# A change to a kernel

A Trainium2 kernel in raw Bass. Each change is traced through the code before it is run; then its result is given, and at the end why.

## The inputs

From the reference program:

~~~python
kernel_name = 'mk_vit_tower_d1_tok_img768_r4_4915f4'
~~~

The reference program's inputs, by name, type and shape:

~~~text
x: float32 [4, 3, 64, 64]
L0_tok_W0: float32 [64, 48]
L0_tok_b0: float32 [64]
L0_tok_W1: float32 [64, 192]
L0_tok_b1: float32 [64]
L0_tok_W2: float32 [64, 768]
L0_tok_b2: float32 [64]
L0_tok_Wf: float32 [192, 192]
L0_tok_bf: float32 [192]
L0_tok_idx0: int32 [4096]
L0_tok_idx1: int32 [1024]
L0_tok_idx2: int32 [256]
L0_attn_W_qkv: float32 [2304, 192]
L0_attn_W_out: float32 [192, 768]
L0_ffn_Wr: float32 [192, 8]
L0_ffn_w1: float32 [8, 192, 768]
L0_ffn_w3: float32 [8, 192, 768]
L0_ffn_w2: float32 [8, 768, 192]
L0_ffn_s1: float32 [192, 768]
L0_ffn_s3: float32 [192, 768]
L0_ffn_s2: float32 [768, 192]
~~~

## The kernel

This version passes the check below. Parts that the changes do not touch are left out, as marked.

~~~python
from contextlib import ExitStack
import numpy as np
import concourse.bass as bass
from concourse import mybir
ALU = mybir.AluOpType
ACT = mybir.ActivationFunctionType
AX = mybir.AxisListType
F32 = mybir.dt.float32
F32R = mybir.dt.float32r
I32 = mybir.dt.int32
P = 128
B = 4
CH = 3
GP = 16
EMB = 64
N1, C1 = 1024, 12
N2, C2 = 256, 48
X12 = 8 * B * C1 + 2 * B * C2
TOK = 256
N = B * TOK
NT = N // P
D = 192
KC = 2
TAIL = D - P
DW = P + 2 * TAIL
PLANES = 3
HEADS = 12
DH = 64
INNER = HEADS * DH
PAIRS = HEADS // 2
AHEAD = PAIRS // 2
LOGIT_GAIN = 8.0
EXPERTS = 8
FF = 768
FM = FF // P
CAP = 320
CT = (P, P, CAP - 2 * P)
SLOTS = EXPERTS * CAP
DROPPED = 8192.0
SHARED_CHUNK = 512
EW = 32 + EXPERTS
RSQRT_START = float(0x5F3759DF)
RW = DW + 2
INIT_ROWS = 5
TRASH = N
LN_EPS = 1e-5
W13 = 2 * FF
def vit_tower(nc, ins, out):
    with ExitStack() as ctx:
        def sem(name):
            return ctx.enter_context(nc.semaphore(name))
        def sb(name, shape, dt=F32, where=ctx):
            return where.enter_context(nc.sbuf_tensor(name, shape, dt))
        slots_in = nc.dram_tensor("slots_in", [SLOTS, RW], F32, kind="Internal").ap()
        bank = ctx.enter_context(nc.psum_tensor("bank", [P, 8, 512], F32))
# ... lines 56 to 77 left out
        mv2 = sb("mv2", [P, NT, 2])
        early = ExitStack()
        wq = sb("wq", [P, PLANES, 3 * INNER], F32R, early)
        wo = sb("wo", [P, PAIRS, D], F32, early)
        negmax = sb("negmax", [P, 3, 2], F32, early)
        rowsum = sb("rowsum", [P, 3, 2], F32, early)
        rinv = sb("rinv", [P, 3, 2], F32, early)
        tok = ExitStack()
        idx0 = sb("idx0_s", [P, 2 * GP], I32, tok)
# ... lines 87 to 102 left out
        bcat = sb("bcat", [P, 2], F32, tok)
        wft = sb("wft", [P, 2, D], F32, tok)
        x0t = sb("x0t", [GP * CH, 2, B, P], F32, tok)
        x1t = sb("x1t", [96, 2, B, 64], F32, tok)
        x2t = sb("x2t", [96, 8, B, 16], F32, tok)
        o1s = sb("o1s", [P, 2, EMB], F32, tok)
        o2s = sb("o2s", [EMB, EMB], F32, tok)
        cat_a = sb("cat_a", [P, 2, B, P], F32, tok)
        cat_b = sb("cat_b", [EMB + 1, 2, B, P], F32, tok)
        tok.close()
        xn = sb("xn", [P, 2, DW], F32, early)
        xt_hi = sb("xt_hi", [P, KC, TOK], F32R, early)
        xt_lo = sb("xt_lo", [P, KC, TOK], F32R, early)
        qs = sb("qs", [P, AHEAD, 2, TOK], F32R, early)
        ks = sb("ks", [P, AHEAD, 2, TOK], F32R, early)
        v = sb("v", [P, 2, INNER], F32, early)
        prob = sb("prob", [P, 3, 2, TOK], F32, early)
        prob_t = sb("prob_t", [P, 2, 2, TOK], F32, early)
        ot = sb("ot", [P, PAIRS, TOK], F32, early)
        early.close()
        late = ctx.enter_context(ExitStack())
        xs = sb("xs", [P, 2, NT, RW], F32, late)
        x2_hi = sb("x2_hi", [P, KC, N], F32R, late)
        hs = sb("hs", [P, FM, N], F32, late)
        gate = sb("gate", [P, 2, 512], F32, late)
        rk = sb("rk", [P, 2, NT, 4], F32, late)
        slot = sb("slot", [P, 2, NT], I32, late)
        base = sb("base", [P, 2, NT], F32, late)
        oh = sb("oh", [P, 2, NT, EW], F32, late)
        score = sb("score", [P, NT, EW], F32, late)
        big = [sb(f"rt{i}", [P, NT, EXPERTS], F32, late) for i in range(5)]
        sml = [sb(f"rs{i}", [P, NT], F32, late) for i in range(8)]
        ranking = ExitStack()
        oh_t = sb("oh_t", [P, 2, N], F32R, ranking)
        sc_t = sb("sc_t", [P, N], F32R, ranking)
        cmp = sb("cmp", [P, 2, N + P], F32, ranking)
        ranking.close()
        he = sb("he", [P, FM, CAP], F32, late)
        xd = sb("xd", [P, 2, 3, RW], F32, late)
        wn = sb("wn", [P, 2, 3, 2], F32, late)
        xd_hi = sb("xd_hi", [P, KC, CAP], F32R, late)
        xd_lo = sb("xd_lo", [P, KC, CAP], F32R, late)
        ye = sb("ye", [P, 2, 3, D], F32, late)
        consts_in = sem("consts_in")
        idx_in = sem("idx_in")
        wqkv_in = sem("wqkv_in")
        wo_in = sem("wo_in")
        wr_in = sem("wr_in")
        w2s_in = sem("w2s_in")
        idx12_in, x12_in = sem("idx12_in"), sem("x12_in")
        g0_in = [sem("g0_in_half0"), sem("g0_in_half1")]
        first_raw_in = [sem("first_raw_in_0"), sem("first_raw_in_1")]
        raw_in = [sem("raw_in_0"), sem("raw_in_1")]
        first_w2e_in = sem("first_w2e_in")
        w2e_in = [sem("w2e_in_0"), sem("w2e_in_1")]
        xd_in = [sem("xd_in_0"), sem("xd_in_1")]
        empty_ready = sem("empty_ready")
        slots_empty = sem("slots_empty")
        scattered = sem("scattered")
        out_base = sem("out_base")
        trash_zeroed = sem("trash_zeroed")
        added = [sem("added_0"), sem("added_1")]
        x12_split = sem("x12_split")
        picks = sem("picks")
        picked = sem("picked")
        picked_copied = sem("picked_copied")
# ... lines 169 to 177 left out
        xn_ready = sem("xn_ready")
        xt_done = sem("xt_done")
        xt_hi_ready = sem("xt_hi_ready")
        xt_lo_ready = sem("xt_lo_ready")
        proj_done = sem("proj_done")
        q_hi_ready = sem("q_hi_ready")
        k_hi_ready = sem("k_hi_ready")
        q_ready = sem("q_ready")
        k_ready = sem("k_ready")
        vproj_done = sem("vproj_done")
        v_ready = sem("v_ready")
        scores_done = [sem("scores_done_even"), sem("scores_done_odd")]
        max_ready = sem("max_ready")
        exp_done = sem("exp_done")
        norm_done = sem("norm_done")
        pt_done = sem("pt_done")
        pt_ready = sem("pt_ready")
        pv_done = sem("pv_done")
        o_ready = sem("o_ready")
        oproj_done = sem("oproj_done")
        resid_done = sem("resid_done")
        pool_hi = sem("pool_hi")
        pool_lo = sem("pool_lo")
        reg_waited = sem("reg_waited")
        raw_split = sem("raw_split")
        xn2_ready = sem("xn2_ready")
        xs1_ready = sem("xs1_ready")
        x2t_done = sem("x2t_done")
        x2_hi_ready = sem("x2_hi_ready")
        x2_lo_ready = sem("x2_lo_ready")
        wr_split = sem("wr_split")
        logits_done = sem("logits_done")
        lsh_ready = sem("lsh_ready")
        ex_ready = sem("ex_ready")
        topk_ready = sem("topk_ready")
        late_zeroed = sem("late_zeroed")
        sct_done = sem("sct_done")
# ... lines 215 to 230 left out
        STEPS = ["t2", "o2", "i2_0", "i2_1", "t1", "o1", "t0_0", "a_0", "t0_1a", "a_1a", "t0_1b", "a_1b"]
        STEP = {s: i + 1 for i, s in enumerate(STEPS)}
        FUSED_AT = (((2, 0), (2, 1), (3, 0), (3, 1)), ((6, 0), (1, 0), (3, 0), (3, 1)))
        NPRE = 6
        X2_BANK = (6, 7, 6, 1)
        MSTEPS = [(c, m) for c in range(N // SHARED_CHUNK) for m in range(FM)]
        GROUPS = [(k, g) for k in range(2) for g in range(NT // 4)]
        block = ctx.enter_context(nc.Block())
        @block.sync
        def _(sp):
# ... lines 241 to 250 left out
            sp.dma_start(raw_qkv, ins["wqkv"]).then_inc(wqkv_in, 16)
            sp.dma_start(wo[:], ins["wo"]).then_inc(wo_in, 16)
            sp.wait_ge(scattered, 16 * 2 * NT)
            def load_slots(e, par):
                full = slots_in[bass.ds(e * CAP, 2 * P), :].rearrange("(t p) d -> p t d", p=P)
                sp.dma_start(xd[:, par, 0:2, :], full).then_inc(xd_in[par], 16)
                sp.dma_start(xd[0:CT[2], par, 2, :], slots_in[bass.ds(e * CAP + 2 * P, CT[2]), :]).then_inc(xd_in[par], 16)
            def load_up(e, par):
                sp.wait_ge(raw_split, e + 2)
                sp.dma_start(raw[:, 1 - par], ins["w13"][bass.ds(e + 2, 1)].rearrange("o p c -> (o p) c")).then_inc(raw_in[1 - par], 16)
            def load_down(e, par):
                sp.wait_ge(ye_done, 3 * e + 3)
                sp.dma_start(w2e[:, par], ins["w2"][bass.ds(e + 2, 1)].rearrange("o p m d -> (o p) m d")).then_inc(w2e_in[par], 16)
# ... lines 264 to 284 left out
        def _(pool):
# ... lines 286 to 292 left out
            def split(n, dst):
                src = raw[:, n % 2]
                pool.wait_ge(first_raw_in[n % 2], 16 if n < 2 else 16 * (1 + 2 * KC))
                nc.gpsimd.tensor_scalar(dst[:, 0:2].rearrange("p c n -> p (c n)"), src, 1.0, 0.0, ALU.mult, ALU.add).then_inc(pool_hi, 1)
                pool.wait_ge(pool_hi, n + 1)
                nc.gpsimd.tensor_tensor(dst[:, 2], src[:, 0:W13], dst[:, 0].bitcast(F32), ALU.subtract).then_inc(pool_lo, 1)
                pool.wait_ge(pool_lo, n + 1)
                nc.gpsimd.tensor_tensor(dst[TAIL:P, 1], src[TAIL:P, W13:2 * W13], dst[TAIL:P, 1].bitcast(F32), ALU.subtract).then_inc(raw_split, 1)
                pool.wait_ge(raw_split, n + 1)
            pool.wait_ge(g0_in[0], 16 * GP)
# ... lines 303 to 335 left out
            def add_rows(e, par, before=None):
                if before is not None:
                    pool.wait_ge(added[1 - par], before)
                for s, rows in enumerate(CT):
                    pool.wait_ge(ye_copied, 3 * e + s + 1)
                    pool.sem_inc(reg_waited, 1)
                    nc.gpsimd.indirect_dma_start(out=out, out_offset=bass.IndirectOffsetOnAxis(ap=wn[0:rows, par, s, 1:2].bitcast(I32), axis=0),
                                                 in_=ye[0:rows, par, s, :], in_offset=None,
                                                 compute_op=ALU.add).then_inc(added[par], 16)
            def next_hi(e, par, landed):
                pool.wait_ge(raw_in[1 - par], 16 * landed)
                pool.wait_ge(gu_done, len(MSTEPS) + FM * e + FM)
                pool.sem_inc(reg_waited, 1)
                nc.gpsimd.tensor_scalar(we[:, par, 0:2].rearrange("p c n -> p (c n)"), raw[:, 1 - par], 1.0, 0.0, ALU.mult, ALU.add).then_inc(pool_hi, 1)
# ... lines 350 to 364 left out
        def _(pe):
            mm = nc.tensor.matmul
            def product(dst, w, x_hi, x_lo):
                mm(dst, w[:, 2], x_hi[:, 0], start=True, stop=False)
                mm(dst, w[:, 0], x_lo[:, 0], start=False, stop=False)
                mm(dst, w[:, 1], x_lo[:, 1], start=False, stop=False)
                mm(dst, w[:, 1], x_hi[:, 1], start=False, stop=False)
                return mm(dst, w[:, 0], x_hi[:, 0], start=False, stop=True)
            def product_by_token(dst, x_hi, x_lo, w):
                mm(dst, x_hi[:, 0], w[:, 2], start=True, stop=False)
                mm(dst, x_lo[:, 0], w[:, 0], start=False, stop=False)
                mm(dst, x_lo[:, 1], w[:, 1], start=False, stop=False)
                mm(dst, x_hi[:, 1], w[:, 1], start=False, stop=False)
                return mm(dst, x_hi[:, 0], w[:, 0], start=False, stop=True)
# ... lines 379 to 403 left out
            for half in range(2):
                mm(bank[0:EMB, 6 + half, :], o2s[:], i2m[:, half], start=True, stop=True).then_inc(pe_tok, 1)
            pe.wait_ge(picks, 2)
            for half in range(2):
# ... lines 408 to 431 left out
            def turn_half(half, first, end):
                for b in range(first, end):
                    t = nc.tensor.transpose(bank[0:GP * CH, half, b * P:(b + 1) * P], s0[:, half, b], ident[:])
                t.then_inc(pe_tok, 1)
            def level_0(half, first, end, turned_half):
                pe.wait_ge(tok_copied, STEP[turned_half])
                mm(bank[0:EMB, 4 + half, first * P:end * P], w0t[:], x0t[:, half, first:end].rearrange("p b t -> p (b t)"),
                   start=True, stop=True).then_inc(pe_tok, 1)
            def fuse(half, images):
                for b in images:
                    bk, place = FUSED_AT[half][b]
                    dst = bank[:, bk, place * D:(place + 1) * D]
                    mm(dst, cat_a[:, half, b], wft[:, 0], start=True, stop=False)
                    t = mm(dst, cat_b[:, half, b], wft[0:EMB + 1, 1], start=False, stop=True)
                t.then_inc(fused, 1)
# ... lines 447 to 459 left out
            def turn_x(b):
                pe.wait_ge(xn_ready, b + 1)
                for c in range(KC):
                    for half in range(2):
                        t = nc.tensor.transpose(bank[:, 6, c * TOK + half * P:c * TOK + (half + 1) * P],
                                                xn[:, half, c * P:(c + 1) * P], ident[:])
                t.then_inc(xt_done, 1)
            def project(col):
                product(bank[:, 4, 0:TOK], wq[:, :, col:col + P], xt_hi, xt_lo).then_inc(proj_done, 1)
            def project_q(b, p, first=False):
                if not first:
                    pe.wait_ge(k_ready, PAIRS * b + p)
                if p == 0:
                    pe.wait_ge(xt_lo_ready, b + 1)
                project(p * P)
            def project_k(b, p):
                pe.wait_ge(q_ready, PAIRS * b + p + 1)
                project(INNER + p * P)
            def project_v(side, sh, bk):
                cols = slice(2 * INNER + side * (INNER // 2), 2 * INNER + (side + 1) * (INNER // 2))
                rows = slice(sh * P, (sh + 1) * P)
                product_by_token(bank[:, bk, 0:INNER // 2], xt_hi[:, :, rows], xt_lo[:, :, rows], wq[:, :, cols]).then_inc(vproj_done, 1)
            def scores(b, p, first=False):
                at = p % AHEAD
                pe.wait_ge(q_ready, PAIRS * b + p + 1)
                pe.wait_ge(k_ready, PAIRS * b + p + 1)
                if not first:
                    pe.wait_ge(exp_done, HEADS * b + 2 * p - 1)
                for half in range(2):
                    cols = slice(half * P, (half + 1) * P)
                    for i, (q_part, k_part) in enumerate(((1, 0), (0, 1), (0, 0))):
                        for side in range(2):
                            rows = slice(side * DH, (side + 1) * DH)
                            t = mm(bank[:, (2 * p + side) % 3, half * TOK:(half + 1) * TOK], qs[rows, at, q_part, cols], ks[rows, at, k_part],
                                   start=(i == 0), stop=(i == 2))
                            if half == 1 and i == 2:
                                t.then_inc(scores_done[side], 1)
            def turn_probs(b, hd):
                u = HEADS * b + hd
                pe.wait_ge(norm_done, u + 1)
                if hd:
                    pe.wait_ge(pt_ready, u)
                for sh in range(2):
                    for half in range(2):
                        t = nc.tensor.transpose(bank[:, 3, sh * TOK + half * P:sh * TOK + (half + 1) * P],
                                                prob[:, hd % 3, half, sh * P:(sh + 1) * P], ident[:])
                t.then_inc(pt_done, 1)
            def values(b, hd):
# ... lines 508 to 513 left out
                if hd % 2 == 0 and hd:
                    pe.wait_ge(o_ready, PAIRS * b + hd // 2)
                rows = slice(hd % 2 * DH, (hd % 2 + 1) * DH)
                for sh in range(2):
                    t = mm(bank[rows, 5, 0:TOK], v[:, sh, hd * DH:(hd + 1) * DH], prob_t[:, hd % 2, sh],
                           start=(sh == 0), stop=(sh == 1))
                t.then_inc(pv_done, 1)
            def project_out(b, half, bk):
                pe.wait_ge(o_ready, PAIRS * b + PAIRS)
                project_out_part(half, bk, range(PAIRS)).then_inc(oproj_done, 1)
            turn_x(0)
            pe.wait_ge(tok_copied, STEP["a_1b"])
            fuse(1, (1,))
            pe.wait_ge(wq_split, 2)
            project_q(0, 0, first=True)
            project_v(0, 0, 7)
            project_k(0, 0)
            pe.wait_ge(xt_lo_ready, 1)
            project_v(0, 1, 6)
            project_q(0, 1)
            pe.wait_ge(h_in, 3)
            fuse(1, (2, 3))
            project_k(0, 1)
            scores(0, 0, first=True)
            project_q(0, 2)
            pe.wait_ge(h_in, 5)
            pe.wait_ge(wo_in, 16)
            project_k(0, 2)
            scores(0, 1)
            turn_probs(0, 0)
            def image(b, last, first=False):
                for hd in range(HEADS):
                    if hd and hd % 2 == 0 and hd < HEADS - 2:
                        scores(b, hd // 2 + 1)
                    elif hd == HEADS - 2 and not last:
                        scores(b + 1, 0)
                    if hd < 2 * AHEAD:
                        (project_k if hd % 2 else project_q)(b, AHEAD + hd // 2)
                    elif hd > 2 * AHEAD and not last:
                        (project_q if hd % 2 else project_k)(b + 1, (hd - 2 * AHEAD - 1) // 2)
                    elif hd > HEADS - 4 and last:
                        turn_x2(hd - (HEADS - 3))
                    if hd == 2 * AHEAD - 1 and not last:
                        pe.wait_ge(v_ready, 4 * b + 4)
                        turn_x(b + 1)
                    if hd:
                        turn_probs(b, hd)
                    if hd == 3:
                        pe.wait_ge(v_ready, 4 * b + 1)
                        project_v(1, 0, 7)
                    if hd == 4:
                        pe.wait_ge(v_ready, 4 * b + 2)
                        project_v(1, 1, 6)
                    if hd > 0:
                        values(b, hd - 1)
                    if hd < 2 and not first:
                        pe.wait_ge(v_ready, 4 * b + 1 + hd)
                        project_out(b - 1, hd, 7 - hd)
                    if hd == 9 and not last:
                        project_v(0, 0, 7)
                    if hd == 10 and not last:
                        project_v(0, 1, 6)
                if not last:
                    project_k(b + 1, AHEAD - 1)
                    scores(b + 1, 1)
                    values(b, HEADS - 1)
                    turn_probs(b + 1, 0)
                else:
                    pe.wait_ge(o_ready, PAIRS * B - 1)
                    project_out_part(0, 4, range(PAIRS - 1))
                    values(b, HEADS - 1)
                    pe.wait_ge(x2_lo_ready, 2)
                    project_out_part(1, 7, range(PAIRS - 1))
                    pe.wait_ge(o_ready, PAIRS * B)
                    project_out_part(0, 4, (PAIRS - 1,)).then_inc(oproj_done, 1)
                    project_out_part(1, 7, (PAIRS - 1,)).then_inc(oproj_done, 1)
            def project_out_part(half, bk, pairs):
                for p in pairs:
                    t = mm(bank[:, bk, 0:D], ot[:, p, half * P:(half + 1) * P], wo[:, p], start=(p == 0), stop=(p == PAIRS - 1))
                return t
            def turn_x2(q):
                pe.wait_ge(xn2_ready, 2 * q + 2)
                if q == 0:
                    pe.wait_ge(v_ready, 4 * B)
                if q == 2:
                    pe.wait_ge(x2_lo_ready, 1)
                for c in range(KC):
                    for i in range(2):
                        t = nc.tensor.transpose(bank[:, X2_BANK[q], c * TOK + i * P:c * TOK + (i + 1) * P],
                                                xs[:, 0, 2 * q + i, c * P:(c + 1) * P], ident[:])
                t.then_inc(x2t_done, 1)
            image(0, False, first=True)
            with pe.Fori(1, B - 1) as b:
                image(b, False)
            image(B - 1, True)
            def logits(tiles):
                for t in tiles:
                    rows = slice(t * P, (t + 1) * P)
                    x = product_by_token(bank[:, 0, t * EXPERTS:(t + 1) * EXPERTS], x2_hi[:, :, rows], x2_lo[:, :, rows], wr)
                return x
            def hidden(n, weights, m, x_hi, x_lo, cols, w):
                pair = 4 + 2 * (m % 2)
                if not (isinstance(n, int) and n < 2):
                    pe.wait_ge(hid_ready, n - 1)
                for half in range(2):
                    at = half * FF + m * P
                    t = product(bank[:, pair + half, 0:w], weights[:, :, at:at + P], x_hi[:, :, cols], x_lo[:, :, cols])
                t.then_inc(gu_done, 1)
            def shared_hidden(n):
                c, m = MSTEPS[n]
                hidden(n, ws, m, x2_hi, x2_lo, slice(c * SHARED_CHUNK, (c + 1) * SHARED_CHUNK), SHARED_CHUNK)
            pe.wait_ge(raw_split, 1)
            pe.wait_ge(wr_split, 2)
# ... lines 627 to 646 left out
            x.then_inc(sct_done, 1)
            def shared_out(t, bk):
                for m in range(FM):
                    x = mm(bank[:, bk, 0:D], hs[:, m, t * P:(t + 1) * P], w2s[:, m], start=(m == 0), stop=(m == FM - 1))
                x.then_inc(ys_done, 1)
            n = NPRE
            pe.wait_ge(late_zeroed, 4)
            pe.wait_ge(w2s_in, 16)
            for i in range(2 * NT):
# ... lines 656 to 661 left out
                for half in range(2):
                    x = mm(bank[:, b0 + half, :], oh_t[:, k, t * P:(t + 1) * P], sc_t[:, half * 512:(half + 1) * 512],
                           start=True, stop=True)
                x.then_inc(rank_rows, 1)
# ... lines 666 to 680 left out
            def turn_slots(e, par, first=False):
                if first:
                    pe.wait_ge(ys_read, NT)
                else:
                    pe.wait_ge(xd_lo_ready, e)
                pe.wait_ge(xd_in[par], 32 * (e // 2 + 1) if isinstance(e, int) else 32 * (e_pair[0] + 1))
                for c in range(KC):
                    for s, rows in enumerate(CT):
                        t = nc.tensor.transpose(bank[:, c, s * P:s * P + rows], xd[0:rows, par, s, c * P:(c + 1) * P],
                                                ident[0:rows, 0:rows])
                t.then_inc(xdt_done, 1)
# ... lines 692 to 726 left out
        def _(sc):
            fn = nc.scalar.activation
            def copied(step, *ops):
                sc.wait_ge(pe_tok, STEP[step])
                for x in ops:
                    last = x()
                last.then_inc(tok_copied, 1)
            def grouped_rows(dst, src, g):
                return fn(dst.rearrange("p b (g c) -> p g b c", g=g), src.rearrange("p (g b c) -> p g b c", g=g, b=dst.shape[1]), ACT.Copy)
            sc.wait_ge(picked, 1)
            fn(x2p[:].rearrange("p q n -> p (q n)"), bank[0:2 * C2, 6, :], ACT.Copy).then_inc(picked_copied, 1)
            sc.wait_ge(turned, 1)
            for q in range(2):
                x = grouped_rows(s2g[:, 2 * q:2 * q + 2], bank[:, 7, q * 4 * C2:(q + 1) * 4 * C2], 2)
            x.then_inc(grouped, 1)
            copied("t2", lambda: fn(x2t[:].rearrange("p g b t -> p b g t"), bank[0:96, 0, :].rearrange("p (b g t) -> p b g t", b=B, g=8), ACT.Copy))
            copied("o2", lambda: fn(o2s[:], bank[0:EMB, 2, 0:EMB], ACT.Copy))
            sc.wait_ge(consts_in, 16 * 12)
            for half in range(2):
                copied(f"i2_{half}", lambda: fn(cat_b[0:EMB, half].rearrange("p b t -> p (b t)"), bank[0:EMB, 6 + half, :],
                                                ACT.Identity, bias=bcat[0:EMB, 1:2]))
            for half in range(2):
                sc.wait_ge(picked, 2 + half)
                fn(x1p[:, half * 512:(half + 1) * 512], bank[0:B * C1, 4 + half, :], ACT.Copy).then_inc(picked_copied, 1)
            sc.wait_ge(turned, 2)
            grouped_rows(s1g[:], bank[:, 0, 0:8 * B * C1], 8).then_inc(grouped, 1)
            copied("t1", lambda: fn(x1t[:].rearrange("p c b t -> p b c t"), bank[0:96, 1, :].rearrange("p (b c t) -> p b c t", b=B, c=2), ACT.Copy))
            copied("o1", lambda: fn(o1s[:].rearrange("p q e -> p (q e)"), bank[:, 3, 0:2 * EMB], ACT.Copy))
            def copy_half(step, half, first, end):
                copied(step, lambda: fn(x0t[:, half, first:end].rearrange("p b t -> p (b t)"), bank[0:GP * CH, half, first * P:end * P], ACT.Copy))
            def copy_level_0(step, half, first, end):
                copied(step, lambda: fn(cat_a[:, half, first:end].rearrange("p b t -> p (b t)"), bank[:, 4 + half, first * P:end * P],
                                        ACT.Identity, bias=bcat[:, 0:1]))
            def copy_h(n, half, b, images):
                bk, place = FUSED_AT[half][b]
                sc.wait_ge(fused, n)
                fn(h[:].rearrange("p (b i) d -> p i b d", i=2)[:, half, b:b + images],
                   bank[:, bk, place * D:(place + images) * D].rearrange("p (b d) -> p b d", b=images), ACT.Copy).then_inc(h_in, 1)
            copy_half("t0_0", 0, 0, B)
            copy_level_0("a_0", 0, 0, B)
# ... lines 767 to 773 left out
            def copy_x(b):
                sc.wait_ge(xt_done, b + 1)
                fn(xt_hi[:].rearrange("p c t -> p (c t)"), bank[:, 6, :], ACT.Copy).then_inc(xt_hi_ready, 1)
            def hi_part(b, p, n, dst, scale, done):
                sc.wait_ge(proj_done, HEADS * b + n)
                if not (isinstance(b, int) and b == 0 and p < AHEAD):
                    for side in range(2):
                        sc.wait_ge(scores_done[side], PAIRS * b + p - AHEAD + 1)
                fn(dst, bank[:, 4, 0:TOK], ACT.Copy, scale=scale).then_inc(done, 1)
            def copy_q(b, p):
                hi_part(b, p, 2 * p + 1, qs[:, p % AHEAD, 0], LOGIT_GAIN, q_hi_ready)
            def copy_k(b, p):
                hi_part(b, p, 2 * p + 2, ks[:, p % AHEAD, 0], 1.0, k_hi_ready)
            def copy_v(n, side, sh, bk):
                sc.wait_ge(vproj_done, n)
                fn(v[:, sh, side * (INNER // 2):(side + 1) * (INNER // 2)], bank[:, bk, 0:INNER // 2], ACT.Copy).then_inc(v_ready, 1)
            def exps(b, hd):
                sc.wait_ge(max_ready, HEADS * b + hd + 1)
                at = hd % 3
                for half in range(2):
                    last = fn(prob[:, at, half], bank[:, at, half * TOK:(half + 1) * TOK], ACT.Exp,
                              bias=negmax[:, at, half:half + 1], accum_out=rowsum[:, at, half:half + 1])
                last.then_inc(exp_done, 1)
            def copy_probs(b, hd):
                u = HEADS * b + hd
                sc.wait_ge(pt_done, u + 1)
                if hd >= 2:
                    sc.wait_ge(pv_done, u - 1)
                fn(prob_t[:, hd % 2].rearrange("p s t -> p (s t)"), bank[:, 3, :], ACT.Copy).then_inc(pt_ready, 1)
            def copy_o(b, p):
                sc.wait_ge(pv_done, HEADS * b + 2 * p + 2)
                fn(ot[:, p], bank[:, 5, 0:TOK], ACT.Copy).then_inc(o_ready, 1)
            copy_x(0)
            copy_h(4, 1, 1, 1)
            copy_q(0, 0)
            copy_v(1, 0, 0, 7)
            copy_k(0, 0)
            copy_v(2, 0, 1, 6)
            copy_q(0, 1)
            copy_h(5, 1, 2, 2)
            copy_k(0, 1)
            exps(0, 0)
            copy_q(0, 2)
            exps(0, 1)
            copy_k(0, 2)
            exps(0, 2)
            copy_probs(0, 0)
            def image(b, last):
                for hd in range(HEADS):
                    if hd < 2 * AHEAD:
                        (copy_k if hd % 2 else copy_q)(b, AHEAD + hd // 2)
                    elif hd > 2 * AHEAD and not last:
                        (copy_q if hd % 2 else copy_k)(b + 1, (hd - 2 * AHEAD - 1) // 2)
                    if 0 < hd < HEADS - 2:
                        exps(b, hd + 2)
                    elif hd and not last:
                        exps(b + 1, hd + 2 - HEADS)
                    if hd > HEADS - 4 and last:
                        copy_x2(hd - (HEADS - 3))
                    if hd == 2 * AHEAD - 1 and not last:
                        sc.wait_ge(proj_done, HEADS * (b + 1))
                        copy_x(b + 1)
                    if hd:
                        copy_probs(b, hd)
                    if hd == 3:
                        copy_v(4 * b + 3, 1, 0, 7)
                    if hd == 4:
                        copy_v(4 * b + 4, 1, 1, 6)
                    if hd >= 2 and hd % 2 == 0:
                        copy_o(b, hd // 2 - 1)
                    if hd == 9 and not last:
                        sc.wait_ge(pv_done, HEADS * b + HEADS // 2)
                        copy_v(4 * b + 5, 0, 0, 7)
                    if hd == 10 and not last:
                        copy_v(4 * b + 6, 0, 1, 6)
                if not last:
                    copy_k(b + 1, AHEAD - 1)
                copy_o(b, PAIRS - 1)
                if not last:
                    exps(b + 1, 2)
                    copy_probs(b + 1, 0)
            def copy_x2(q):
                sc.wait_ge(x2t_done, q + 1)
                fn(x2_hi[:, :, q * TOK:(q + 1) * TOK], bank[:, X2_BANK[q], :].rearrange("p (c t) -> p c t", c=KC), ACT.Copy).then_inc(x2_hi_ready, 1)
            with sc.Fori(0, B - 1) as b:
                image(b, False)
            image(B - 1, True)
            def silu(n, m, w):
                sc.wait_ge(gu_done, n + 1)
                if not (isinstance(n, int) and n < 2):
                    sc.wait_ge(hid_ready, n - 1)
                fn(gate[:, m % 2, 0:w], bank[:, 4 + 2 * (m % 2), 0:w], ACT.Silu).then_inc(gate_ready, 1)
            for n in range(NPRE):
                silu(n, MSTEPS[n][1], SHARED_CHUNK)
                if n == 1:
                    copy_x2(3)
                    sc.wait_ge(xn2_ready, NT)
                    fn(xs[:, 1, :, 0:DW], xs[:, 0, :, 0:DW], ACT.Copy).then_inc(xs1_ready, 1)
                if n == 2:
                    sc.wait_ge(lsh_ready, 1)
                    fn(big[1][:], big[0][:], ACT.Exp).then_inc(ex_ready, 1)
            sc.wait_ge(late_zeroed, 4)
            sc.wait_ge(sct_done, 1)
            fn(sc_t[0:EW], bank[0:EW, 0:2, :].rearrange("p a c -> p (a c)"), ACT.Copy).then_inc(sct_copied, 1)
            sc.wait_ge(sct_done, 2)
            fn(oh_t[0:EW, 0], bank[0:EW, 2:4, :].rearrange("p a c -> p (a c)"), ACT.Copy).then_inc(sct_copied, 1)
            sc.wait_ge(sct_done, 3)
            fn(oh_t[0:EW, 1], bank[0:EW, 0:2, :].rearrange("p a c -> p (a c)"), ACT.Copy).then_inc(sct_copied, 1)
            for n in range(NPRE, len(MSTEPS)):
                silu(n, MSTEPS[n][1], SHARED_CHUNK)
            def split_slots(e):
                sc.wait_ge(xdt_done, e + 1)
                fn(xd_hi[:], bank[:, 0:KC, 0:CAP], ACT.Copy).then_inc(xd_hi_ready, 1)
            def copy_out(e, par, stored=None):
                if stored is not None:
                    sc.wait_ge(added[par], stored)
                for s, rows in enumerate(CT):
                    sc.wait_ge(ye_done, 3 * e + s + 1)
                    fn(ye[0:rows, par, s], bank[0:rows, 2 + (3 * par + s) % 2, 0:D], ACT.Copy,
                       scale=wn[0:rows, par, s, 0:1]).then_inc(ye_copied, 1)
            def expert(e, par, last, stored=None):
                for m in range(FM):
                    silu(len(MSTEPS) + FM * e + m, m, CAP)
                if not last:
                    split_slots(e + 1)
                copy_out(e, par, stored)
# ... lines 900 to 908 left out
        def _(vec):
# ... lines 910 to 913 left out
            def step(x):
                x.then_inc(dve, 1)
                steps[0] += 1
                vec.wait_ge(dve, offset[0] + steps[0])
            vec.wait_ge(x12_in, 16)
            nc.vector.tensor_copy(x12_hi[:], x12[:]).then_inc(x12_split, 1)
            vec.wait_ge(x12_split, 1)
            tt(x12_lo[:], x12[:], x12_hi[:].bitcast(F32), ALU.subtract).then_inc(x12_split, 1)
            vec.wait_ge(idx12_in, 32)
            for k in range(2):
# ... lines 924 to 929 left out
            def split_lo(src, dst, cols, signal):
                tt(dst[:, 2, cols], src[:, 0, cols], dst[:, 0, cols].bitcast(F32), ALU.subtract)
                tt(dst[TAIL:P, 1, cols], src[TAIL:P, 1, cols], dst[TAIL:P, 1, cols].bitcast(F32), ALU.subtract).then_inc(signal, 1)
            vec.wait_ge(wr_in, 16)
            nc.vector.tensor_copy(wr[:, 0:KC], wr_raw[:]).then_inc(wr_split, 1)
            vec.wait_ge(wr_split, 1)
            split_lo(wr_raw, wr, slice(0, EXPERTS), wr_split)
            vec.wait_ge(empty_ready, 1)
            vec.wait_ge(consts_in, 16 * 12)
# ... lines 939 to 942 left out
            vec.wait_ge(wq_split, 1)
            split_lo(raw_qkv, wq, slice(0, 3 * INNER), wq_split)
            def regroup(half):
                vec.wait_ge(g0_in[half], 16 * GP)
                nc.vector.tensor_copy(s0[:, half].rearrange("p b (g c) -> p b g c", g=GP),
                                      g0[:, half].rearrange("p g (b c) -> p b g c", b=B)).then_inc(grouped_0, 1)
            def inv_std(m, a, n):
                cols = slice(a, a + n)
                var, y, t, half_v = ve[:, cols], rstd[:, cols], nt1[:, cols], hv[:, cols]
                newton = [lambda: tt(t, y, y, ALU.mult), lambda: tt(t, t, half_v, ALU.mult), lambda: stt(y, t, 1.5, y, ALU.add, ALU.mult)]
                return [lambda: ts(var, m[:, cols, 1], LN_EPS, None, ALU.add),
                        lambda: ts(y.bitcast(I32), var.bitcast(I32), 1, None, ALU.arith_shift_right),
                        lambda: ts(y.bitcast(I32), y.bitcast(I32), -1.0, RSQRT_START, ALU.mult, ALU.add),
                        lambda: ts(half_v, var, -0.5, None, ALU.mult)] + 3 * newton
            def moments_of(t):
                return [lambda: nc.vector.bn_stats(stats[:, t], h[:, t]),
                        lambda: nc.vector.bn_aggr(mv[:, t], stats[:, t])]
            def aggregate(t):
                return lambda: nc.vector.bn_aggr(mv2[:, t], stats2[:, t])
            def settle():
                vec.wait_ge(dve, offset[0] + steps[0])
            def tick(n=1):
                for _ in range(n):
                    if chain:
                        settle()
                        chain.pop(0)().then_inc(dve, 1)
                        steps[0] += 1
            def run(fs):
                for f in fs:
                    step(f())
# ... lines 973 to 978 left out
            def normalize(b):
                for half in range(2):
                    t = 2 * b + half
                    m = mv[:, bass.ds(t, 1), 0]
                    r = rstd[:, bass.ds(t, 1)]
                    for to, cols in ((slice(0, D), slice(0, D)), (slice(D, DW), slice(P, D))):
                        x = ts(xn[:, half, to], h[:, bass.ds(t, 1), cols].rearrange("p o d -> p (o d)"), m, r, ALU.subtract, ALU.mult)
                x.then_inc(xn_ready, 1)
            def rest_x(b):
                vec.wait_ge(xt_hi_ready, b + 1)
                tt(xt_lo[:].rearrange("p c t -> p (c t)"), bank[:, 6, :], xt_hi[:].rearrange("p c t -> p (c t)").bitcast(F32),
                   ALU.subtract).then_inc(xt_lo_ready, 1)
            def rest_q(b, p):
                at = p % AHEAD
                vec.wait_ge(q_hi_ready, PAIRS * b + p + 1)
                stt(qs[:, at, 1], bank[:, 4, 0:TOK], LOGIT_GAIN, qs[:, at, 0].bitcast(F32), ALU.mult, ALU.subtract).then_inc(q_ready, 1)
            def rest_k(b, p):
                at = p % AHEAD
                vec.wait_ge(k_hi_ready, PAIRS * b + p + 1)
                tt(ks[:, at, 1], bank[:, 4, 0:TOK], ks[:, at, 0].bitcast(F32), ALU.subtract).then_inc(k_ready, 1)
            def head_max(b, hd):
                vec.wait_ge(scores_done[hd % 2], PAIRS * b + hd // 2 + 1)
                nc.vector.tensor_reduce(negmax[:, hd % 3], bank[:, hd % 3, :].rearrange("p (h s) -> p h s", h=2), AX.X, ALU.max,
                                        negate=True).then_inc(max_ready, 1)
            def head_norm(b, hd):
                vec.wait_ge(exp_done, HEADS * b + hd + 1)
                at = hd % 3
                step(nc.vector.reciprocal(rinv[:, at], rowsum[:, at]))
                for half in range(2):
                    x = ts(prob[:, at, half], prob[:, at, half], rinv[:, at, half:half + 1], None, ALU.mult)
                x.then_inc(norm_done, 1)
            normalize(0)
            rest_x(0)
            rest_q(0, 0)
            rest_k(0, 0)
            rest_q(0, 1)
            rest_k(0, 1)
            head_max(0, 0)
            rest_q(0, 2)
            head_max(0, 1)
            head_norm(0, 0)
            rest_k(0, 2)
            head_max(0, 2)
            head_norm(0, 1)
            def add_heads(b, half, bk):
                vec.wait_ge(oproj_done, 2 * b + half + 1)
                ht = h[:, bass.ds(2 * b + half, 1)].rearrange("p o d -> p (o d)")
                st = stats2[:, bass.ds(2 * b + half, 1)].rearrange("p o d -> p (o d)")
                tt(ht, bank[:, bk, 0:D], ht, ALU.add).then_inc(resid_done, 1)
                vec.wait_ge(resid_done, 2 * b + half + 1)
                step(nc.vector.bn_stats(st, ht))
            def image(b, last, first=False):
                if first:
                    vec.wait_ge(h_in, 5)
                    for t in (2, 3):
                        chain.extend(moments_of(t))
                    chain.extend(inv_std(mv, 2, 2))
                    others = [f for t in range(4, NT) for f in moments_of(t)] + inv_std(mv, 4, NT - 4)
                for hd in range(HEADS):
                    if 0 < hd < HEADS - 2:
                        head_max(b, hd + 2)
                    elif hd and not last:
                        head_max(b + 1, hd + 2 - HEADS)
                    tick(2)
                    if 0 < hd < HEADS - 1:
                        head_norm(b, hd + 1)
                    elif hd and not last:
                        head_norm(b + 1, 0)
                    tick(1)
                    if hd < 2 * AHEAD:
                        (rest_k if hd % 2 else rest_q)(b, AHEAD + hd // 2)
                    elif hd > 2 * AHEAD and not last:
                        (rest_q if hd % 2 else rest_k)(b + 1, (hd - 2 * AHEAD - 1) // 2)
                    tick(3 if hd < 3 else last)
                    if hd in (1, 2) and not first:
                        add_heads(b - 1, hd - 1, 8 - hd)
                    if hd == 2 and last:
                        chain.extend(aggregate(t) for t in range(NT - 2))
                        chain.extend(inv_std(mv2, 0, NT - 2))
                    if hd == 3 and not last:
                        if first:
                            assert not chain
                            settle()
                            chain.extend(others)
                        vec.wait_ge(xt_done, b + 1)
                        normalize(b + 1)
                    if hd == 2 * AHEAD - 1 and not last:
                        rest_x(b + 1)
                    if hd == 8 and last:
                        assert not chain
                        settle()
                        vec.wait_ge(proj_done, HEADS * B)
                    if HEADS - 4 <= hd < HEADS - 1 and last:
                        for t in range(2):
                            normalize_2(2 * (hd - (HEADS - 4)) + t)
                    if hd > HEADS - 4 and last:
                        rest_x2(hd - (HEADS - 3))
                if first:
                    assert not chain
                    settle()
                if not last:
                    rest_k(b + 1, AHEAD - 1)
                    head_max(b + 1, 2)
                    head_norm(b + 1, 1)
                else:
                    add_heads(b, 0, 4)
                    add_heads(b, 1, 7)
            def normalize_2(t):
                ts(xs[:, 0, t, 0:D], h[:, t], mv2[:, t, 0:1], rstd[:, t:t + 1], ALU.subtract, ALU.mult)
                ts(xs[:, 0, t, D:DW], h[:, t, P:D], mv2[:, t, 0:1], rstd[:, t:t + 1], ALU.subtract, ALU.mult).then_inc(xn2_ready, 1)
            def rest_x2(q):
                vec.wait_ge(x2_hi_ready, q + 1)
                cols = slice(q * TOK, (q + 1) * TOK)
                tt(x2_lo[:, :, cols], bank[:, X2_BANK[q], :].rearrange("p (c t) -> p c t", c=KC), x2_hi[:, :, cols].bitcast(F32),
                   ALU.subtract).then_inc(x2_lo_ready, 1)
            image(0, False, first=True)
            before = steps[0]
            per_image = HEADS + 2
            with vec.Fori(1, B - 1) as b:
                offset[0] = per_image * (b - 1)
                image(b, False)
            assert steps[0] - before == per_image
            offset[0] = per_image * (B - 3)
            image(B - 1, True)
# ... lines 1103 to 1107 left out
            def wide(x):
                return x.unsqueeze(2).to_broadcast([P, NT, EXPERTS])
            def mul_hidden(n, m, dst, w):
                vec.wait_ge(gate_ready, n + 1)
                tt(dst, gate[:, m % 2, 0:w], bank[:, 5 + 2 * (m % 2), 0:w], ALU.mult).then_inc(hid_ready, 1)
            done = [0]
            def shared_mul():
                n = done[0]
                if n < len(MSTEPS):
                    c, m = MSTEPS[n]
                    mul_hidden(n, m, hs[:, m, c * SHARED_CHUNK:(c + 1) * SHARED_CHUNK], SHARED_CHUNK)
                    done[0] += 1
# ... lines 1120 to 1131 left out
            step(nc.vector.tensor_reduce(m1, lg, AX.X, ALU.max))
            tt(ls, lg, wide(m1), ALU.subtract).then_inc(lsh_ready, 1)
            vec.wait_ge(ex_ready, 1)
            ex = big[1][:]
            step(nc.vector.tensor_reduce(s1, ex, AX.X, ALU.add))
            step(nc.vector.reciprocal(r1, s1))
            step(tt(pr, ex, wide(r1), ALU.mult))
            def choose(k, vals, top, idx):
                step(nc.vector.tensor_reduce(top, vals, AX.X, ALU.max))
                step(tt(key, vals, wide(top), ALU.is_lt))
                step(stt(key, key, float(EXPERTS), iota8[:], ALU.mult, ALU.add))
                step(nc.vector.tensor_reduce(idx, key, AX.X, ALU.min))
                tt(oh[:, k, :, 32:EW], iota8[:], wide(idx), ALU.is_equal)
                step(tt(chosen[k], iota8[:], wide(idx), ALU.is_equal))
            vec.wait_ge(late_zeroed, 2)
            choose(0, pr, p1, i1)
# ... lines 1148 to 1150 left out
            shared_mul()
            step(tt(tmp, p1, p2, ALU.add))
            step(ts(tmp, tmp, 1e-9, None, ALU.max))
            step(nc.vector.reciprocal(r1, tmp))
            step(tt(xs[:, 0, :, DW], p1, r1, ALU.mult))
            step(tt(xs[:, 1, :, DW], p2, r1, ALU.mult))
            step(tt(ls, chosen[0], wide(xs[:, 0, :, DW]), ALU.mult))
            step(tt(key, chosen[1], wide(xs[:, 1, :, DW]), ALU.mult))
            step(tt(ls, ls, key, ALU.add))
            step(tt(tmp8, chosen[0], chosen[1], ALU.add))
            stt(score[:, :, 32:EW], tmp8, -1.0, ls, ALU.add, ALU.add)
# ... lines 1162 to 1167 left out
            tt(sc_t[32:EW], bank[32:EW, 0:2, :].rearrange("p a c -> p (a c)"), sc_t[32:EW].bitcast(F32),
               ALU.subtract).then_inc(sc_lo_ready, 1)
            def add_shared(t, bk):
                vec.wait_ge(ys_done, t + 1)
                tt(h[:, t], bank[:, bk, 0:D], h[:, t], ALU.add).then_inc(ys_read, 1)
            n_group = 0
            for i in range(2 * NT):
# ... lines 1175 to 1192 left out
                if t % 4 == 3:
# ... lines 1194 to 1198 left out
                    step(tt(s, s, r, ALU.add))
                    tt(slot[:, k, g], s, base[:, k, g], ALU.add).then_inc(slot_ready, 1)
                    n_group += 1
                    vec.wait_ge(slot_ready, n_group)
# ... lines 1203 to 1205 left out
            def rest_slots(e, par, added_before=None):
                vec.wait_ge(xd_hi_ready, e + 1)
                if added_before is not None:
                    vec.wait_ge(added[par], added_before)
                nc.vector.tensor_copy(wn[:, par, 0:2], xd[:, par, 0:2, DW:RW])
                nc.vector.tensor_copy(wn[0:CT[2], par, 2], xd[0:CT[2], par, 2, DW:RW])
                tt(xd_lo[:], bank[:, 0:KC, 0:CAP], xd_hi[:].bitcast(F32), ALU.subtract).then_inc(xd_lo_ready, 1)
            def next_lo(e, par, m):
                w = W13 // (FM // 2)
                cols = slice(m // 2 * w, (m // 2 + 1) * w)
                src, dst = raw[:, par].rearrange("p (c n) -> p c n", c=KC), we[:, 1 - par]
                if m == 0:
                    vec.wait_ge(pool_hi, e + 3)
                if m % 2 == 0:
                    tt(dst[:, 2, cols], src[:, 0, cols], dst[:, 0, cols].bitcast(F32), ALU.subtract)
                else:
                    x = tt(dst[TAIL:P, 1, cols], src[TAIL:P, 1, cols], dst[TAIL:P, 1, cols].bitcast(F32), ALU.subtract)
                    if m == FM - 1:
                        x.then_inc(raw_split, 1)
            def expert(e, par, added_before=None, splits=True):
                if not (isinstance(e, int) and e == 0):
                    vec.wait_ge(ye_done, 3 * e)
                for m in range(FM):
                    mul_hidden(len(MSTEPS) + FM * e + m, m, he[:, m], CAP)
                    if splits:
                        next_lo(e, par, m)
                if not (isinstance(e, int) and e == EXPERTS - 1):
                    rest_slots(e + 1, 1 - par, added_before)
# ... lines 1234 to 1241 left out
def _interp(n_in, n_out):
    pos = (np.arange(n_out, dtype=np.float32) + np.float32(0.5)) * np.float32(n_in / n_out) - np.float32(0.5)
    pos = np.clip(pos, 0.0, n_in - 1).astype(np.float32)
    i0 = np.floor(pos).astype(np.int64)
    i1 = np.minimum(i0 + 1, n_in - 1)
    w = (pos - i0).astype(np.float32)
    m = np.zeros((n_in, n_out), np.float32)
    m[i0, np.arange(n_out)] += np.float32(1.0) - w
    m[i1, np.arange(n_out)] += w
    return m
def _layout(x, W0, b0, W1, b1, W2, b2, Wf, bf, idx0, idx1, idx2, Wqkv, Wout, Wr, w1, w3, w2, s1, s3, s2):
    def patches(p):
        n = 64 // p
        return x.reshape(B, CH, n, p, n, p).transpose(2, 4, 0, 3, 5, 1).reshape(n * n, B * p * p * CH)
# ... lines 1256 to 1282 left out
    rows = np.arange(P * INIT_ROWS).reshape(P, INIT_ROWS)
# ... lines 1284 to 1288 left out
    def chunks(w):
        tail = np.concatenate([w[..., P:, :], w[..., P:, :]], -2)
        return np.stack([w[..., 0:P, :], tail], -2)
# ... lines 1292 to 1299 left out
def kernel(x, L0_tok_W0, L0_tok_b0, L0_tok_W1, L0_tok_b1, L0_tok_W2, L0_tok_b2, L0_tok_Wf, L0_tok_bf,
# ... lines 1301 to 1309 left out
    ins = {k: nc.dram_tensor(f"in_{k}", a.shape, mybir.dt.from_np(a.dtype), kind="ExternalInput").ap() for k, a in arrays.items()}
    out = nc.dram_tensor("out_tokens", (N + CAP, D), F32, kind="ExternalOutput").ap()
# ... lines 1312 to 1315 left out
~~~

## The check

Each version is built for the chip and then run in the instruction-level simulator with its race detector on. The run must end, and the outputs must be finite and agree with the reference within bounds. A version can fail by a data race, a semaphore race, a deadlock, NaN or inf, wrong values, a read of memory that it has not written, or a refusal by the build. The simulator fills memory that was never written with NaN and refuses most reads of bytes that still belong to an earlier tile. The race detector takes semaphore waits and drains, with what follows from them, as order. Queue order serves between TensorE's matmuls and transposes, except in the row-tile case below; on another engine it does not order a compute instruction's write after an earlier compute instruction's read, whatever the distance. It also counts as data races, when nothing orders them, two engines on one PSUM bank and 32-partition quadrant, reads included; two matmuls from different row tiles of one tiling mode into one bank and quadrant; and two Pool instructions in which different Q7 cores both read or both write the same 16 partitions, the cores being counted from each operand's start partition. A wait on an engine's compute instruction covers its earlier compute instructions. Most reads of SBUF or PSUM bytes last written under another tensor's name are refused, padding included.

## Change 1, to the kernel above

~~~diff
--- before.py
+++ after.py
@@ -118,7 +118,8 @@
         v = sb("v", [P, 2, INNER], F32, early)
         prob = sb("prob", [P, 3, 2, TOK], F32, early)
         prob_t = sb("prob_t", [P, 2, 2, TOK], F32, early)
-        ot = sb("ot", [P, PAIRS, TOK], F32, early)
+        ot = sb("ot", [P, 2, PAIRS, TOK], F32R, early)
+        wos = sb("wos", [P, 2, PAIRS, D], F32R, early)
         early.close()
         late = ctx.enter_context(ExitStack())
         xs = sb("xs", [P, 2, NT, RW], F32, late)
@@ -147,6 +148,8 @@
         idx_in = sem("idx_in")
         wqkv_in = sem("wqkv_in")
         wo_in = sem("wo_in")
+        wo_hi_ready = sem("wo_hi_ready")
+        wo_split = sem("wo_split")
         wr_in = sem("wr_in")
         w2s_in = sem("w2s_in")
         idx12_in, x12_in = sem("idx12_in"), sem("x12_in")
@@ -193,6 +196,7 @@
         pt_done = sem("pt_done")
         pt_ready = sem("pt_ready")
         pv_done = sem("pv_done")
+        o_hi_ready = sem("o_hi_ready")
         o_ready = sem("o_ready")
         oproj_done = sem("oproj_done")
         resid_done = sem("resid_done")
@@ -537,7 +541,7 @@
             scores(0, 0, first=True)
             project_q(0, 2)
             pe.wait_ge(h_in, 5)
-            pe.wait_ge(wo_in, 16)
+            pe.wait_ge(wo_split, 1)
             project_k(0, 2)
             scores(0, 1)
             turn_probs(0, 0)
@@ -589,7 +593,10 @@
                     project_out_part(1, 7, (PAIRS - 1,)).then_inc(oproj_done, 1)
             def project_out_part(half, bk, pairs):
                 for p in pairs:
-                    t = mm(bank[:, bk, 0:D], ot[:, p, half * P:(half + 1) * P], wo[:, p], start=(p == 0), stop=(p == PAIRS - 1))
+                    rows = slice(half * P, (half + 1) * P)
+                    for i, (o_part, w_part) in enumerate(((0, 1), (1, 0), (0, 0))):
+                        t = mm(bank[:, bk, 0:D], ot[:, o_part, p, rows], wos[:, w_part, p],
+                               start=(p == 0 and i == 0), stop=(p == PAIRS - 1 and i == 2))
                 return t
             def turn_x2(q):
                 pe.wait_ge(xn2_ready, 2 * q + 2)
@@ -802,7 +809,7 @@
                 fn(prob_t[:, hd % 2].rearrange("p s t -> p (s t)"), bank[:, 3, :], ACT.Copy).then_inc(pt_ready, 1)
             def copy_o(b, p):
                 sc.wait_ge(pv_done, HEADS * b + 2 * p + 2)
-                fn(ot[:, p], bank[:, 5, 0:TOK], ACT.Copy).then_inc(o_ready, 1)
+                fn(ot[:, 0, p], bank[:, 5, 0:TOK], ACT.Copy).then_inc(o_hi_ready, 1)
             copy_x(0)
             copy_h(4, 1, 1, 1)
             copy_q(0, 0)
@@ -812,6 +819,8 @@
             copy_q(0, 1)
             copy_h(5, 1, 2, 2)
             copy_k(0, 1)
+            sc.wait_ge(wo_in, 16)
+            fn(wos[:, 0], wo[:], ACT.Copy).then_inc(wo_hi_ready, 1)
             exps(0, 0)
             copy_q(0, 2)
             exps(0, 1)
@@ -996,6 +1005,9 @@
                 at = p % AHEAD
                 vec.wait_ge(k_hi_ready, PAIRS * b + p + 1)
                 tt(ks[:, at, 1], bank[:, 4, 0:TOK], ks[:, at, 0].bitcast(F32), ALU.subtract).then_inc(k_ready, 1)
+            def rest_o(b, p):
+                vec.wait_ge(o_hi_ready, PAIRS * b + p + 1)
+                tt(ot[:, 1, p], bank[:, 5, 0:TOK], ot[:, 0, p].bitcast(F32), ALU.subtract).then_inc(o_ready, 1)
             def head_max(b, hd):
                 vec.wait_ge(scores_done[hd % 2], PAIRS * b + hd // 2 + 1)
                 nc.vector.tensor_reduce(negmax[:, hd % 3], bank[:, hd % 3, :].rearrange("p (h s) -> p h s", h=2), AX.X, ALU.max,
@@ -1020,6 +1032,8 @@
             rest_k(0, 2)
             head_max(0, 2)
             head_norm(0, 1)
+            vec.wait_ge(wo_hi_ready, 1)
+            tt(wos[:, 1], wo[:], wos[:, 0].bitcast(F32), ALU.subtract).then_inc(wo_split, 1)
             def add_heads(b, half, bk):
                 vec.wait_ge(oproj_done, 2 * b + half + 1)
                 ht = h[:, bass.ds(2 * b + half, 1)].rearrange("p o d -> p (o d)")
@@ -1050,6 +1064,8 @@
                     elif hd > 2 * AHEAD and not last:
                         (rest_q if hd % 2 else rest_k)(b + 1, (hd - 2 * AHEAD - 1) // 2)
                     tick(3 if hd < 3 else last)
+                    if hd >= 2 and hd % 2 == 0:
+                        rest_o(b, hd // 2 - 1)
                     if hd in (1, 2) and not first:
                         add_heads(b - 1, hd - 1, 8 - hd)
                     if hd == 2 and last:
@@ -1078,9 +1094,11 @@
                     settle()
                 if not last:
                     rest_k(b + 1, AHEAD - 1)
+                    rest_o(b, PAIRS - 1)
                     head_max(b + 1, 2)
                     head_norm(b + 1, 1)
                 else:
+                    rest_o(b, PAIRS - 1)
                     add_heads(b, 0, 4)
                     add_heads(b, 1, 7)
             def normalize_2(t):
~~~

### Trace

1. Hunks in order.
- `ot` becomes `[P, 2, PAIRS, TOK]` F32R, 12288 bytes per partition instead of 6144. `wos`, `[P, 2, PAIRS, D]` F32R, 9216 bytes, is added after it.
- Semaphores `wo_hi_ready` and `wo_split` are added, then `o_hi_ready`.
- TensorE prologue: `pe.wait_ge(wo_in, 16)` becomes `pe.wait_ge(wo_split, 1)`, in the same place.
- `project_out_part`: one matmul per pair becomes three, over hi/lo parts of `ot` and `wos`.
- ScalarE `copy_o` writes `ot[:, 0, p]` from bank 5 and increments `o_hi_ready`.
- ScalarE prologue: waits `wo_in`, then copies `wo` into `wos[:, 0]`.
- VectorE: new `rest_o` reads bank 5, writes `ot[:, 1, p]` and increments `o_ready`.
- VectorE prologue: after `head_norm(0, 1)`, waits `wo_hi_ready` and writes `wos[:, 1]`, incrementing `wo_split`.
- VectorE `image`: `rest_o` at even hd from 2 on, and once at the end of each branch.

2. Space. The growth is 6144 + 9216 = 15360 bytes. The printed surviving early tensors come to about 73.3 KB before, so about 88.6 KB after. The printed late ones are about 82.8 KB, so the surviving early tensors become the larger by about 6 KB. The permanent tensors are partly in left-out lines 56 to 77, so a total cannot be formed. Nothing printed shows an overflow.

3. Operand legality. `fn(wos[:, 0], wo[:], ACT.Copy)` is SBUF to SBUF with equal `[P, 6, 192]` shapes. `tt(wos[:, 1], wo[:], wos[:, 0].bitcast(F32), ALU.subtract)` has two SBUF inputs, both starting at partition 0, so the different-quadrant VectorE hazard does not arise. `rest_o` takes one input from PSUM (bank 5) and one from SBUF, within the Trainium skill's limit of one PSUM tensor input per VectorE instruction. The matmuls pair F32R with F32R, as `scores` does with `qs` and `ks`.

4. Accumulation in `project_out_part`. For p = 0 the first product has `start` true, and only p = 5, i = 2 has `stop`. That is one group of 18 matmuls per half. In the last image the group is split: `range(PAIRS - 1)` issues 15 with one start, and `(PAIRS - 1,)` issues 3 with the stop. The bank is 4 or 7 as before. The flags fit one group, and hi·lo + lo·hi + hi·hi is the decomposition used in `scores`.

5. Bank 5 hand-over. `values` increments `pv_done`; `copy_o(b, p)` waits `HEADS * b + 2 * p + 2`; `rest_o(b, p)` waits `o_hi_ready` at `PAIRS * b + p + 1`. For b = 0, p = 0 those are 2 and 1; for b = 3, p = 5 they are 48 and 24. ScalarE and VectorE therefore read bank 5 one after the other. TensorE rewrites the bank for the next pair of an image only after `pe.wait_ge(o_ready, PAIRS * b + hd // 2)`, and for the first pair of a later image behind the wait on `o_ready` in `project_out`; `o_ready` now comes from the second reader. This place closes.

6. Reuse of `ot` across images. `copy_o(b, 0)` overwrites `ot[:, 0, 0]`, which `project_out(b - 1, 1, 6)` read. It waits for `pv_done` from `values(b, 1)`, issued at hd 2, after `project_out` at hd 1. The Trainium skill says matmuls complete in program order, so the increment covers the read; `rest_o` follows through `o_hi_ready`. No `step` call is added, so `per_image = HEADS + 2` still holds.

7. The changed wait in the TensorE prologue. Its order is:
`project_q(0, 2)`
`pe.wait_ge(h_in, 5)`
`pe.wait_ge(wo_split, 1)`
`project_k(0, 2)`
`scores(0, 1)`.
Projections so far: q0 → `proj_done` 1, k0 → 2, q1 → 3, k1 → 4, q2 → 5. The sixth increment comes from `project_k(0, 2)`, which lies behind the wait on `wo_split`.

Question: can `wo_split` reach 1 without that sixth projection? The only added increment is `tt(wos[:, 1], ...).then_inc(wo_split, 1)` on VectorE.

8. VectorE order up to that line: `rest_q(0, 2)`, `head_max(0, 1)`, `head_norm(0, 0)`, `rest_k(0, 2)`, `head_max(0, 2)`, `head_norm(0, 1)`, then `vec.wait_ge(wo_hi_ready, 1)` and the subtract.
- `rest_q(0, 2)` needs `q_hi_ready` 3, from `copy_q(0, 2)` on `proj_done` 5. Reachable.
- `head_max(0, 1)` needs `scores_done[1]` at 1, from `scores(0, 0)`, already issued. Reachable.
- `head_norm(0, 0)` needs `exp_done` 1, from `exps(0, 0)`. Reachable.
- `rest_k(0, 2)` executes `vec.wait_ge(k_hi_ready, PAIRS * b + p + 1)`, which is 3.

9. ScalarE side. `k_hi_ready` 1 and 2 come from `copy_k(0, 0)` and `copy_k(0, 1)`. The third comes from `copy_k(0, 2)`, whose `hi_part` waits `proj_done` at 0 + 2·2 + 2 = 6. Before it ScalarE passes `wos[:, 0]` (on `wo_in`, which the sync queue's DMA raises), `exps(0, 0)`, `copy_q(0, 2)` and `exps(0, 1)` (`max_ready` 2). It then stops at `proj_done` 6.

The cycle is closed: TensorE waits `wo_split` 1 before `project_k(0, 2)`; VectorE waits `k_hi_ready` 3 before the `wos[:, 1]` subtract; ScalarE waits `proj_done` 6 before giving `k_hi_ready` 3. Each queue issues its waits in program order, so nothing can step around.

10. A second dependence through the same wait: `head_max(0, 2)`, also ahead of the subtract, needs `scores_done[0]` at 2, from `scores(0, 1)`, also behind `wo_split`. The old `wo_in` came from a DMA issued by sync, independent of these engines, so it formed no such ring.

11. Could something fail earlier? The only new access before the stall is the `wos[:, 0]` write. It follows `copy_h(5, 1, 2, 2)`, which waits `fused` 5, so TensorE has finished its last `cat_a` and `wft` reads. Its source `wo` is waited for at `wo_in` 16. No earlier race or unwritten read is visible on the printed lines.

12. Weighing. The ring of steps 7 to 9 is certain on every schedule and is met in the first image's prologue, before any `project_out`. The space total stays open but gives no positive sign of refusal. The forecast is a deadlock.

Verdict before the run: it deadlocks (chance of passing: 2 in 100).

### Result

The version deadlocked.

~~~text
DeadlockException: Deadlock detected!
simulate(): machine quiescent with 17 timeline(s) still parked — deadlock:
  Core 0: DVE waits for ACT, ACT waits for PE, PE waits for DVE.
  The program has branches, so an instruction said to be still to come may never run.
  Core 0: DVE is stuck at I-3559 (TensorTensor, kernel.py:1007): k_hi_ready (Sem147) is 2 and must be >= 3. ACT I-2858 (Activation, k
~~~

## Trying a fix

Steps 7 to 9 found the ring. The message's `k_hi_ready` (Sem147) at 2, needing 3, is DVE's wait in `rest_k(0, 2)`; the ACT line is cut. TensorE needs `wo_split` only before its first `project_out`, in image 1, so its wait can follow `turn_probs(0, 0)`.

~~~diff
--- before.py
+++ after.py
@@ -542,8 +542,8 @@
             project_q(0, 2)
             pe.wait_ge(h_in, 5)
-            pe.wait_ge(wo_split, 1)
             project_k(0, 2)
             scores(0, 1)
             turn_probs(0, 0)
+            pe.wait_ge(wo_split, 1)
             def image(b, last, first=False):
                 for hd in range(HEADS):
~~~

`project_k(0, 2)` and `scores(0, 1)` now supply `proj_done` 6 and `scores_done[0]` 2 before TensorE waits, so VectorE can reach the `wos` subtract. The wait still precedes every read of `wos`. The printed `rest_o` waits and bank 5 hand-overs close in the loop and the last image. The remaining risk is a left-out Pool wait that frees late tensors over the enlarged `ot` and `wos`; it looks small, and a pass is likely. Chance of passing: 88 in 100.

The patched version passed the check.

The pass confirms that the prologue ring is gone and that the image loop and the last image run to the end with the three-product `project_out_part`; it was not run on a chip. This cures the fault. The wait only moves behind `turn_probs(0, 0)`, still ahead of each `wos` read, so no part of the change is given up. The Pool wait in the forecast was a guess at left-out lines; no race appeared there. No other printed place needs mending.

## Why change 1 failed

The rule is that a set of semaphore waits must be satisfiable: no engine may wait for an increment that depends on work queued behind that same wait. It follows from the code, and the Trainium skill's page "Debugging Trainium Hangs" lists it among the causes of hangs, so a chip would hang too (not run). Before the change, the awaited increment came from a DMA on the sync queue, outside this ring.

The trace in hindsight. The first forecast, of a deadlock, was right, and steps 7 to 9 decided it.

Step 10's further dependence is real as well. The patched version lacks it, since the moved wait follows `scores(0, 1)`.

The space total left open in step 2, which rested on left-out lines, is settled: the failing version built and ran in the simulator, and the patched version has the same buffers. The simulator pass also agrees with steps 4 to 6 on the accumulation and the hand-overs, though it proves nothing about the chip.

To carry over. When a wait is added, moved or given another semaphore, list everything that must happen before the awaited increment, through the other engines too, and check that none of it needs an instruction queued behind that wait.
